# A change to a kernel

A Trainium2 kernel in Tile. Each change is traced through the code before it is run; then its result is given, and at the end why.

## The inputs

From the reference program:

~~~python
kernel_name = 'mk_macaron_d2_jaxref_r8_47e290'
~~~

The reference program's inputs, by name, type and shape:

~~~text
L0_attn_x: float32 [2, 1024, 128]
L0_attn_W_qkv: float32 [384, 128]
L0_attn_b_qkv: float32 [384]
L0_ffn_Win: float32 [128, 64]
L0_ffn_bin_: float32 [64]
L0_ffn_W1: float32 [64, 16]
L0_ffn_b1: float32 [64, 16]
L0_ffn_W2: float32 [64, 16]
L0_ffn_b2: float32 [64]
L0_ffn_Wout: float32 [64, 128]
L0_ffn_bout: float32 [128]
L1_attn_Wi_f: float32 [772, 128]
L1_attn_conv_w_f: float32 [512, 1, 4]
L1_attn_conv_b_f: float32 [512]
L1_attn_dt_bias_f: float32 [4]
L1_attn_A_log_f: float32 [4]
L1_attn_D_f: float32 [4]
L1_attn_norm_w_f: float32 [256]
L1_attn_Wo_f: float32 [128, 256]
L1_attn_Wi_b: float32 [772, 128]
L1_attn_conv_w_b: float32 [512, 1, 4]
L1_attn_conv_b_b: float32 [512]
L1_attn_dt_bias_b: float32 [4]
L1_attn_A_log_b: float32 [4]
L1_attn_D_b: float32 [4]
L1_attn_norm_w_b: float32 [256]
L1_attn_Wo_b: float32 [128, 256]
L1_ffn_gate_w: float32 [8, 128]
L1_ffn_w1: float32 [8, 128, 448]
L1_ffn_w2: float32 [8, 448, 128]
L1_ffn_w3: float32 [8, 128, 448]
~~~

## The kernel

This version passes the check below. Parts that the changes do not touch are left out, as marked.

~~~python
import math
from contextlib import ExitStack
from functools import partial
from itertools import chain
import numpy as np
import concourse.bass as bass
import concourse.tile as tile
from concourse import mybir
F32 = mybir.dt.float32
F32R = mybir.dt.float32r
I32 = mybir.dt.int32
AF = mybir.ActivationFunctionType
ALU = mybir.AluOpType
AX = mybir.AxisListType
PSUM = bass.MemoryType.PSUM
DRAM = bass.MemoryType.DRAM
B, T, D = 2, 1024, 128
NB = T // 128
E, CAP = 8, 320
NSLOT = E * CAP
FBS = (128, 128, 128, 64)
YB = 107
HOT = (6, 7)
WARM = 0
LOP = "PP"
KSE = "VAPP"
CHAIN = 3
NACT = 6
JORD = (4, 0, 5, 1, 6, 2, 7, 3)
EPS = 1e-5
SCALE = 1.0 / math.sqrt(8.0)
BOUND = 40.0
LG = "11"
YF = "00"
YA = "22"
HP = "00"
AHEAD, CVP, LB, LC = 1, 1, 4, 6
TICKS = 2
PRE1 = 16
BUFS = dict(**{"as": 1}, raw=2, yg=3, rd=3, L=2, cth=1, xdt=2, xde=2, zs=2, ym=3, H=2, yT=2, xb=2, Gm=2, avs=1, o=2, mxq=1, sh=1, shh=1, shl=1)
SLOTS = (dict(xT="0", xn="1", cc="23"), dict(xT="4", xn="5", cc="68", r="68", sg="9", P="012374"))
E0 = dict(M="012345")
G1 = dict(A="6", B="7")
E1 = dict(M=("234567", "234567", "23567"))
L0 = dict(C="0", Q="1", T="1", R="2", Z="2", Y="3")
L1 = dict(C="4", Q="5", T="5", R="6", Z="6", Y="7")
H0 = dict(A="1")
H1 = dict(A="5")
P1 = dict(A="7")
F0 = dict(M="0123456")
F1 = dict(M=("01234567", "01234567", "01234567", "012345"), O="67")
def _bc(ap, shape):
    return ap.broadcast_to(shape)
class Net:
    def __init__(self, ctx, tc, I, out, stages=6):
        self.tc, self.nc, self.I, self.out, self.stages = tc, tc.nc, I, out, stages
        ec = ctx.enter_context
        pool = lambda st, name, **k: st.enter_context(tc.tile_pool(name=name, bufs=1, reuse_waits="tile", **k))
        self.cst = ec(tc.tile_pool(name="cst", bufs=1))
        self.sm = ec(tc.tile_pool(name="sm", bufs=2))
        self.dr = ec(tc.tile_pool(name="dr", bufs=1, space=DRAM))
        self.wp = pool(ctx, "wp")
        k4 = pool(ctx, "k4")
        A = ExitStack()
        self.big = pool(A, "att")
        with ExitStack() as S:
            self.ps, self.k4 = pool(S, "psA", space=PSUM), pool(S, "k4A")
            self.phase((dict(t="0123456789abc"),) * 2, False, A="012", B="34567")
            self.setup()
            self.run(self.ffn0(0, weights=self.ffnw))
# ... lines 71 to 73 left out
            else:
                self.run(self.ffn0(1))
        self.k4 = k4
        if stages > 1:
            self.md = self.big2 = pool(A, "att2")
            with ExitStack() as S:
                self.ps = pool(S, "psB", space=PSUM)
                self.phase((dict(t="0123456"),) * 2, True, A="0", B="0")
                self.prep(0, 0)
                self.guard(0)
# ... lines 84 to 88 left out
        P = ExitStack()
        self.ps = pool(P, "psC", space=PSUM)
        self.phase(SLOTS, False)
        self.big, self.mw, self.md = pool(ctx, "rest"), pool(ctx, "mw"), pool(ctx, "mdB")
        if stages > 3:
            self.moew()
# ... lines 95 to 109 left out
        elif stages > 3:
            self.go(0, {}, self.gather(0))
            self.go(1, E1, chain(self.moe(1), self.gather(1)))
        for b, f in enumerate((F0, F1)):
            if stages > 5:
                self.go(b, f, self.moe(b, HOT if b else ()))
# ... lines 116 to 119 left out
    def go(self, b, banks, gen):
        self.banks[b] = banks
        for _ in gen:
            pass
    def store(self, b):
        for i in range(NB):
            self.nc.sync.dma_start(self.out[b, i * 128 : (i + 1) * 128, :], self.x[b][:, i, :])
            yield 0.2
    def early(self):
        if self.stages > 2:
            yield from self.ffn0(0, self.moe_pre if self.stages > 3 else None)
    def phase(self, slots, shadow, **banks):
        self.slots, self.shadow, self.banks, self.turn = slots, shadow, [banks, banks, {}, {}], {}
        self.wide = slots is SLOTS
        self.lnact = False
    @staticmethod
    def run(gen):
        for _ in gen:
            pass
    def pt(self, b, role, shape, name):
        q = self.banks[b].get(role) or self.banks[b]["M"]
        if not isinstance(q, str):
            q = q[min(self.step // 2, len(q) - 1)]
        k = self.turn[q] = self.turn.get(q, -1) + 1
        return self.ps.tile(shape, F32, name=name, tag="p" + q[k % len(q)], bufs=1)
    def t4(self, b, shape, name, role="t", dt=F32):
        q = self.slots[b].get(role) or self.slots[b]["t"]
        k = self.turn["s" + q] = self.turn.get("s" + q, -1) + 1
        c = q[k % len(q)]
        return (self.md if c in "789" and self.wide else self.k4).tile(shape, dt, name=name, tag="s" + c, bufs=1)
    def t1(self, b, shape, name, tag, dt=F32):
        return self.md.tile(shape, dt, name=name, tag=f"{tag}{b}", bufs=BUFS[tag])
    def ts(self, shape, name, b=0, dt=F32):
        n = math.prod(shape[1:])
        tag, bufs = ("ts1", 8) if n == 1 else ("ts16", 10) if n <= 16 else ("ts", 12)
        return self.sm.tile(shape, dt, name=name, tag=f"{tag}{b}", bufs=bufs)
    def ctile(self, name, shape, dt=F32):
        return self.cst.tile(shape, dt, name=name, tag=name)
    def cload(self, name, q=None, pool=None):
        ap = self.I[name]
        t = (pool or self.cst).tile(list(ap.shape), F32, name="c_" + name, tag="c_" + name)
        (q or self.nc.sync).dma_start(t, ap)
        return t
    def setup(self):
        nc, I = self.nc, self.I
        self.x, self.rt, self.lnout, self.lnh, self.ms, self.xc, self.cnt, self.sc, self.hot = [], {}, {}, {}, {}, {}, {}, {}, {}
        for b in range(B):
            self.x.append(self.ctile(f"x{b}", [128, NB, D]))
        self.loadx(0)
        self.fpk = self.wp.tile([128, 4, D], F32, name="fpk", tag="W2")
        self.win2 = self.fpk[:, 0]
# ... lines 171 to 176 left out
        nc.scalar.dma_start(self.bo, I["bout"])
        self.ident = c[:, 0:128]
        self.Ule = c[:, 128:256]
        self.Lge = c[:, 256:384]
# ... lines 181 to 187 left out
        self.slot = c[:, 756:762].rearrange("p (e j) -> p e j", e=2)
# ... lines 189 to 193 left out
        self.Xd = [self.dr.tile([NSLOT, D], F32, name=f"Xd{b}", tag=f"Xd{b}") for b in range(B)]
        self.vwd = self.dr.tile([len(HOT) * 2 * NB, 128], F32, name="vwd", tag="vwd")
        self.Yd = [self.dr.tile([NSLOT, D], F32, name=f"Yd{b}", tag=f"Yd{b}") for b in range(B)]
        self.gate = self.cload("gate", nc.scalar)
    def loadx(self, b):
        for h in range(2):
            rows = self.I["x"][b, h * 512 : (h + 1) * 512].rearrange("(i p) d -> p i d", p=128)
            self.nc.sync.dma_start(self.x[b][:, h * 4 : h * 4 + 4, :], rows)
    def warm(self):
        nc = self.nc
        z = self.t4(0, [128, 512], "z", dt=mybir.dt.bfloat16)
        nc.vector.memset(z, 0.0)
        for _ in range(WARM):
            nc.tensor.matmul(self.pt(0, "B", [128, 512], "pw"), z[:, 0:128], z, start=True, stop=True)
    def ffnw(self):
# ... lines 209 to 213 left out
        self.V = self.wp.tile([128, 8, D], F32, name="V", tag="W4")
        for j in range(8 - CHAIN):
            nc.gpsimd.tensor_scalar(self.V[:, j, :], wo2, self.w2c[:, j : j + 1], 0.5, ALU.mult, ALU.mult)
        pr = self.ctile("ffnpr", [128, 8])
        nc.vector.tensor_mul(pr, self.w2c, self.b1c)
# ... lines 219 to 229 left out
    def clear(self):
        nc = self.nc
        zz = self.t4(0, [128, 1024], "zz")
        nc.gpsimd.memset(zz, 0.0)
        for b in range(B):
            v = self.Xd[b].rearrange("(p r) d -> p (r d)", p=128)
            for s in range(0, 2560, 512):
                nc.sync.dma_start(v[:, s : s + 512], zz[:, 0:512])
            yield 1.0
    def mambaw(self):
        nc, I = self.nc, self.I
        self.wz = self.wp.tile([128, 512], F32, name="wz", tag="W2")
        nc.sync.dma_start(self.wz, I["wz"])
        nc.gpsimd.tensor_scalar(self.wz, self.wz, 0.5, 0.0, ALU.mult, ALU.add)
        self.wx = self.wp.tile([128, 2, 4, 128], F32, name="wx", tag="W4")
        nc.sync.dma_start(self.wx, I["wx"])
        self.wdt = self.cload("wdt", nc.sync, self.mw)
        mc = self.cload("mconv", nc.sync, self.mw)
        nc.vector.tensor_scalar(mc, mc, 0.5, None, ALU.mult)
        self.convw = mc[:, :, :, 0:4]
        self.convb = mc[:, :, :, 4:5]
        nw = self.cload("normw", nc.sync, self.mw)
        self.wo = self.cload("wo", nc.sync, self.mw)
        for d in range(2):
            for k in range(2):
                nc.vector.tensor_scalar(self.wo[:, d, k, :], self.wo[:, d, k, :], nw[:, d, k : k + 1], None, ALU.mult)
        hb = self.mw.tile([128, 2, 8], F32, name="hb", tag="hb")
        nc.sync.dma_start(hb, I["headp"].partition_broadcast(128))
        self.dtb = hb[:, 0, :]
        self.Abc = self.mw.tile([128, 8], F32, name="Abc", tag="Abc")
# ... lines 260 to 262 left out
        self.Dg = self.mw.tile([128, 4, 128], F32, name="Dg", tag="Dg")
# ... lines 264 to 267 left out
    def ln(self, b, h, half=False):
        nc = self.nc
        x = self.x[b]
        if self.lnh.get(b) is None:
            small = lambda name, w, n: self.sm.tile([128, NB] + w, F32, name=name, tag=f"{name}{b}", bufs=n)
# ... lines 273 to 279 left out
        xn, xT = self.lnout[b]
# ... lines 281 to 293 left out
        pt = self.pt(b, "A", [128, 512], "pt")
# ... lines 295 to 301 left out
        yield 1.0
    def proj(self, b, w, xT, n):
        ps = self.pt(b, "B", [128, 512], "proj")
        self.nc.tensor.matmul(ps, w, xT[:, n * 512 : (n + 1) * 512], start=True, stop=True)
        return ps
    def ffn0(self, b, then=None, weights=None):
# ... lines 308 to 316 left out
        xn, xT = self.lnout[b]
        x = self.x[b].rearrange("p i d -> p (i d)")
        for n in range(2):
# ... lines 320 to 336 left out
            else:
                nc.scalar.activation(s2, ps, AF.Identity, bias=self.bin2)
                po = self.pt(b, "B", [128, 4, D], "po")
                g, first = None, [True]
                def outs(r, w, last=False):
                    for i in range(4):
                        q = slice(i * 128, (i + 1) * 128)
                        nc.tensor.matmul(po[:, i, :], r[:, q], w, start=first[0], stop=last and i == 3)
                        first[0] = False
# ... lines 346 to 367 left out
    def attw(self):
# ... lines 369 to 371 left out
        self.bv = self.big.tile([128, D], F32, name="bv", tag="bv")
        nc.scalar.dma_start(self.bv, self.I["bv"].partition_broadcast(128))
        self.cs = self.cload("rope", nc.sync, self.big)
        qk = self.big.tile([128, 3, T], F32R, name="qk", tag="qk")
# ... lines 376 to 379 left out
        self.vaug = [self.big.tile([128, NB, 168], F32, name=f"va{b}", tag=f"va{b}") for b in range(B)]
# ... lines 381 to 383 left out
        self.shift = [self.dr.tile([32, T], F32, name=f"shift{b}", tag=f"shift{b}") for b in range(B)]
# ... lines 385 to 388 left out
    def flag(self):
# ... lines 390 to 404 left out
        fl = self.sm.tile([1, 1], I32, name="fl", tag="fl", bufs=1)
        nc.vector.tensor_scalar(fl, bm, (BOUND / (SCALE * (D + 1))) ** 2, None, ALU.is_gt)
        self.rv = nc.values_load(fl[0:1, 0:1], min_val=0, max_val=1)
    def qkv(self, b):
# ... lines 409 to 411 left out
        xn, xT = self.lnout[b]
        hl = [[self.big.tile([128, T], F32R, name="hl", tag="hl", bufs=8) for _ in range(2)] for _ in range(2)]
# ... lines 414 to 428 left out
                sub = nc.gpsimd.tensor_sub if self.shadow or LOP[t] == "P" else nc.vector.tensor_sub
# ... lines 430 to 444 left out
    def guard(self, b):
        nc, tc = self.nc, self.tc
        with tc.If(self.rv > 0):
            if True:
# ... lines 449 to 461 left out
                pm = self.pt(b, "A", [128, 128], "pm")
                nc.tensor.transpose(pm, mxq.rearrange("p h i -> p (h i)"), self.ident)
                sh = self.t1(b, [128, 128], "sh", "sh")
                nc.vector.tensor_scalar(sh, pm, -1.0, None, ALU.mult)
                shh = self.t1(b, [128, 128], "shh", "shh", F32R)
                shl = self.t1(b, [128, 128], "shl", "shl", F32R)
                nc.vector.tensor_copy(shh, sh)
                nc.vector.tensor_sub(shl, sh, shh.bitcast(F32))
                for h in range(16):
                    for t, s in enumerate((shh, shl)):
                        nc.sync.dma_start(
                            self.shift[b][2 * h + t, :].rearrange("(i q) -> i q", q=128),
                            s.bitcast(F32)[h * NB : (h + 1) * NB, :],
                        )
    def prep(self, b, hg):
        nc = self.nc
        qhl, khl = self.split[b]
        qS, kst = self.qS[hg % 2], self.kst
        src = slice(hg * 32, hg * 32 + 32)
        for t, (iq, ik) in enumerate(((0, 0), (0, 1), (1, 0))):
            dst = slice(t * 32, t * 32 + 32)
            nc.sync.dma_start(kst.bitcast(F32)[dst, :], khl[ik][src, :])
            nc.sync.dma_start(qS.bitcast(F32)[dst, :], qhl[iq][src, :])
        kS = self.big2.tile([128, 4, T], F32R, name="kS", tag="kS", bufs=2)
        for h in range(4):
            if (b or hg) or KSE[h] == "P":
                nc.gpsimd.tensor_scalar(kS[:, h, :], kst.bitcast(F32), self.hsel[:, h : h + 1], 1.0, ALU.mult, ALU.mult)
            elif KSE[h] == "A":
                nc.scalar.activation(kS[:, h, :], kst.bitcast(F32), AF.Copy, scale=self.hsel[:, h : h + 1])
            else:
                nc.vector.tensor_scalar(kS[:, h, :], kst.bitcast(F32), self.hsel[:, h : h + 1], None, ALU.mult)
        self.ready = qS, kS
    def shifts(self, b, hg):
        self.nc.sync.dma_start(self.ready[0].bitcast(F32)[96:104, :], self.shift[b][hg * 8 : hg * 8 + 8, :])
        return self.ready
    def attn(self, b, side):
        nc, tc = self.nc, self.tc
        va = self.vaug[b]
        S = {0: self.shifts(b, 0)}
        U = [(hg, n, kb) for hg in range(4) for n in range(2) for kb in range(NB)]
        P, av = {}, {}
        def scores(u):
            hg, n, kb = U[u]
            qS, kS = S[hg]
            P[u] = self.big2.tile([128, 4, 512], F32, name="P", tag="P", bufs=2)
            for pr in range(2):
                sc = self.ps.tile([128, 2, 512], F32, name="sc", tag="p2", bufs=3)
# ... lines 509 to 517 left out
        def values(u):
            hg, n, kb = U[u]
            if kb == 0:
                av[hg, n] = self.ps.tile([128, 512], F32, name="av", tag="av", bufs=1)
            p = P.pop(u)
            for h in range(4):
                c0 = (hg * 4 + h) * 9
                nc.tensor.matmul(
# ... lines 526 to 529 left out
                    stop=(kb == NB - 1),
                    tile_position=(0, h * 32),
                )
            if kb == NB - 1:
                avs = self.t1(b, [128, 512], "avs", "avs")
                nc.vector.tensor_copy(avs, av[hg, n])
                av[hg, n] = avs
        def finish(u):
            hg, n, kb = U[u]
            avs = av.pop((hg, n))
            pT = self.ps.tile([128, 2, 512], F32, name="pT", tag="p2", bufs=3)
            pT = pT[:, 0, :].rearrange("p (j h c) -> p j h c", j=4, h=4)
            for j in range(4):
                nc.tensor.transpose(pT[:, j].rearrange("p h c -> p (h c)"), avs[:, j * 128 : (j + 1) * 128], self.ident)
            rin = self.sm.tile([128, 4, 4, 1], F32, name="rin", tag="rin", bufs=2)
            nc.vector.reciprocal(rin, pT[:, :, :, 8:9])
            o = self.t1(b, [128, 4, 4, 8], "o", "o")
            nc.vector.tensor_tensor(o, pT[:, :, :, 0:8], _bc(rin, [128, 4, 4, 8]), ALU.mult)
            xs = self.x[b][:, n * 4 : n * 4 + 4, hg * 32 : hg * 32 + 32]
            nc.vector.tensor_add(xs, xs, o.rearrange("p j h c -> p j (h c)"))
        p0 = tc.cur_priority
        with tc.manual_schedule(engines={mybir.EngineType.PE, mybir.EngineType.Activation}):
            for u in range(len(U) + 2):
                if u < len(U):
                    hg, n, kb = U[u]
                    if n == 0 and kb == 2 and hg < 3:
                        self.prep(b, hg + 1)
                        S[hg + 1] = self.shifts(b, hg + 1)
                    scores(u)
                if 0 <= u - 1 < len(U):
                    values(u - 1)
                if u >= 2 and U[u - 2][2] == NB - 1:
                    finish(u - 2)
        with tc.high_priority(offset=tc.cur_priority - p0):
            self.run(side)
    def moew(self):
        nc = self.nc
        self.w13h, self.w13l = [], []
        self.w2 = self.big.tile([128, E, 4, D], F32, name="w2", tag="w2")
        nc.sync.dma_start(self.w2[:, :, 0:3, :], self.I["w2a"])
        for q in range(2):
            nc.sync.dma_start(self.w2[64 * q : 64 * q + 64, q::2, 3, :], self.I["w2b"][:, q::2])
        for e in range(E):
            t = self.big.tile([128, 2, 896], F32R, name="w13", tag=f"w13{e}")
            h, l = t[:, 0], t[:, 1]
            for k, c0 in enumerate(range(0, 896, 256)):
                c1 = min(c0 + 256, 896)
                raw = self.t1(1, [128, c1 - c0], "raw", ("xdt", "xde", "zs")[(4 * e + k) % 3])
                nc.sync.dma_start(raw, self.I["w13"][:, e, c0:c1])
                hk, lk = h[:, c0:c1], l[:, c0:c1]
                r0 = 64 * (e % 2)
                halves = ((), (), ((0, 128),), ((r0, r0 + 64),))[k]
                if k == 0:
                    nc.scalar.activation(hk, raw, AF.Copy, scale=0.5)
                    nc.vector.scalar_tensor_tensor(lk, raw, 0.5, hk.bitcast(F32), ALU.mult, ALU.subtract)
                else:
                    for p, q in halves:
                        nc.gpsimd.tensor_scalar(raw[:, p:q], raw[:, p:q], 0.5, 0.0, ALU.mult, ALU.add)
                    nc.scalar.activation(hk, raw, AF.Copy)
                    nc.vector.tensor_sub(lk, raw, hk.bitcast(F32))
            self.w13h.append(h), self.w13l.append(l)
    def route(self, b, h, hot):
        lim = float(hot[0] * CAP if hot else NSLOT)
        nc = self.nc
        xT = self.lnout[b, h]
        sh3 = [128, 4, E]
        pl = self.pt(b, "A", sh3, "pl")
        for i in range(4):
            nc.tensor.matmul(pl[:, i, :], xT[:, i * 128 : (i + 1) * 128], self.gate, start=True, stop=True)
        st = lambda name, shape=sh3, dt=F32: self.ts(shape, name, b, dt)
        mx = st("lmx", [128, 4, 1])
        nc.vector.tensor_reduce(mx, pl, AX.X, ALU.max)
        lg = st("lg")
        nc.vector.tensor_tensor(lg, pl, _bc(mx, sh3), ALU.subtract)
        yield 1.0
        ex = st("ex")
        nc.scalar.activation(ex, lg, AF.Exp)
        sme = st("sme", [128, 4, 1])
        nc.vector.tensor_reduce(sme, ex, AX.X, ALU.add)
        nc.vector.reciprocal(sme, sme)
        p = st("p")
        nc.vector.tensor_tensor(p, ex, _bc(sme, sh3), ALU.mult)
        desc = self.desc.rearrange("p (i e) -> p i e", e=E)
        ohs, ms = [], []
        cur = p
        for k in range(2):
# ... lines 616 to 623 left out
            nc.vector.tensor_tensor(oh, eq, _bc(mm, sh3), ALU.is_equal)
            ohs.append(oh), ms.append(m)
            if k == 0:
                cur = st("p2")
                nc.vector.scalar_tensor_tensor(cur, oh, -2.0, p, ALU.mult, ALU.add)
        small = lambda name, w, dt=F32, n=1: self.sm.tile([128] + w, dt, name=name, tag=f"{name}{b}", bufs=n)
# ... lines 630 to 634 left out
        M = st("M", [128, E, 4])
# ... lines 636 to 640 left out
        pp = self.pt(b, "A", [128, E * 4], "pp")
        nc.tensor.matmul(pp, self.Um1, Mf, start=True, stop=False)
        if h == 1:
            tot = st("tot", [128, E, 4])
            nc.vector.tensor_tensor(tot, inc, _bc(self.cnt[b][:, :, 3:4], [128, E, 4]), ALU.add)
            inc = tot
        nc.tensor.matmul(pp, self.ones, inc.rearrange("p e i -> p (e i)"), start=False, stop=True)
        big = st("big", [128, E * 4])
        nc.vector.tensor_scalar(big, pp, CAP + 0.5, 1e6, ALU.is_gt, ALU.mult)
        v = st("v", [128, E * 4])
        nc.vector.tensor_add(v, pp, self.soff)
        nc.vector.tensor_add(v, v, big)
        yield 1.0
        vv = v.rearrange("p (e i) -> p i e", i=4)
        q = slice(h * 4, h * 4 + 4)
        d = st("d", [128, 2, 4])
        for k in range(2):
# ... lines 658 to 664 left out
        if hot:
            dk, mk = self.hot[b]
            nc.gpsimd.tensor_copy(dk[:, :, q], d)
            for k in range(2):
                nc.gpsimd.tensor_scalar(mk[:, k, q], ms[k].rearrange("p i o -> p (i o)"), 0.5, 0.0, ALU.mult, ALU.add)
            dw = st("dw", [128, 2, 4])
        else:
# ... lines 672 to 677 left out
    def onehot(self, b, hot):
        nc = self.nc
        dk, mk = self.hot[b]
        vw = self.ts([128, len(hot), 2, NB], "vw", b)
        for n, e in enumerate(hot):
            a = self.ts([128, 2, NB], "hota", b)
            nc.vector.tensor_scalar(a, dk, float(e * CAP), None, ALU.is_ge)
            nc.vector.scalar_tensor_tensor(a, dk, float((e + 1) * CAP), a, ALU.is_lt, ALU.mult)
            for c, m in enumerate((dk, mk)):
                t = self.ts([128, 2, NB], "hott", b)
                nc.vector.tensor_mul(t, a, m)
                nc.vector.tensor_add(vw[:, n, c, :], t[:, 0], t[:, 1])
        w = len(hot) * 2 * NB
        pv = self.pt(b, "M", [w, 128], "pvw")
        nc.tensor.transpose(pv, vw.rearrange("p n c i -> p (n c i)"), self.ident)
        row = self.t1(b, [w, 128], "vwT", "yT")
        nc.vector.tensor_copy(row, pv)
        nc.sync.dma_start(self.vwd, row)
        rows = self.vwd.rearrange("(n c h i) t -> n c h (i t)", n=len(hot), c=2, h=2)
        P = self.P = {e: [self.t4(b, [YB, T], "P", "P") for _ in range(3)] for e in hot}
        loads = [(n, h) for n in range(len(hot)) for h in range(2)]
        vu = {}
        def load(n, h):
            vu[n, h] = [self.t1(0, [YB, 512], "vb", tag) for tag in ("rd", "L")]
            for c, t in enumerate(vu[n, h]):
                nc.sync.dma_start(t, rows[n, c, h].partition_broadcast(YB))
        load(*loads[0])
        yield
        for k, (n, h) in enumerate(loads):
            v, u = vu[n, h]
            if k + 1 < len(loads):
                load(*loads[k + 1])
            for j in range(3):
                o = P[hot[n]][j][:, h * 512 : (h + 1) * 512]
                ins = nc.vector.tensor_scalar(o, v, self.slot[:YB, n, j : j + 1], None, ALU.is_equal)
                self.tc.keep_in_program_order(ins)
                nc.gpsimd.tensor_mul(o, o, u)
                yield
    def moe_pre(self, b, h, hot=(), full=False):
        nc, tc = self.nc, self.tc
        yield from self.ln(b, h, not full)
        yield from self.route(b, h, hot)
        xn = self.lnout[b][0]
        ix = self.rt[b][0]
        if h == 0:
            self.sc[b] = []
        for i in range(h * 4, h * 4 + 4):
            for k in range(2):
                ins = nc.gpsimd.indirect_dma_start(
                    out=self.Xd[b],
                    out_offset=bass.IndirectOffsetOnAxis(ap=ix[:, k, i : i + 1], axis=0),
                    in_=xn[:, i, :],
                    in_offset=None,
                    bounds_check=NSLOT - 1,
                    oob_is_err=False,
                )
                for q in self.sc[b]:
                    tc.declare_no_dep(ins.ins, q.ins, reason="the rows of a scatter are disjoint")
                self.sc[b].append(ins)
            yield 2.2
    def moe(self, b, hot=()):
        nc = self.nc
        xs, gs = {}, {}
        def mm(ps, e, c0, n=128):
            w = slice(c0, c0 + n)
            wh, wl, (xh, xl) = self.w13h[e], self.w13l[e], xs[e]
            nc.tensor.matmul(ps, wh[:, w], xh, start=True, stop=False)
            nc.tensor.matmul(ps, wh[:, w], xl, start=False, stop=False)
            nc.tensor.matmul(ps, wl[:, w], xh, start=False, stop=True)
        def gated(th, u, p1, p3):
            nc.scalar.activation(th, p1, AF.Tanh)
            nc.vector.scalar_tensor_tensor(u, th, 1.0, p3, ALU.add, ALU.mult)
            nc.vector.tensor_mul(u, u, p1)
        def block(e, f):
            p1, p3 = self.pt(b, "M", [128, CAP], "ph1"), self.pt(b, "M", [128, CAP], "ph3")
            mm(p1, e, (0, 128, 512)[f])
            mm(p3, e, (256, 384, 640)[f])
            u = self.t1(b, [128, CAP], "u", ("xdt", "xde", "zs")[f])
            gated(self.t1(b, [128, CAP], "th", "ym"), u, p1, p3)
            gs.setdefault(e, []).append(u)
        def tail(e):
            p = self.pt(b, "M", [128, CAP], "pht")
            mm(p, e, 768)
            th = self.t1(b, [128, CAP], "th", "ym")
            if e % 2 == 0:
                gs["t"] = self.t1(b, [128, CAP], "u", "H")
            u = gs["t"]
            gs[e].append(u)
            r, q = slice(64 * (e % 2), 64 * (e % 2) + 64), slice(64 - 64 * (e % 2), 128 - 64 * (e % 2))
            gated(th[r], u[r], p[r], p[q])
        self.step = 0
        self.xload(b, 0, xs)
        side = self.onehot(b, hot) if hot else iter(())
        for e in range(E):
            self.step = e
            block(e, 0)
            if e != 1:
                next(side, None)
            yield 1.4
            if e > 0:
                self.yout(b, e - 1, gs, hot)
            if hot and e == hot[0]:
                yield from self.gather(b)
            if e < E - 1:
                self.xload(b, e + 1, xs)
            yield 2.0
            for f in (1, 2):
                block(e, f)
                if e > 0:
                    next(side, None)
                yield 1.4
            tail(e)
            yield 0.7
        self.yout(b, E - 1, gs, hot)
        if hot:
            for h in range(2):
# ... lines 794 to 796 left out
    def gather(self, b, blocks=range(NB)):
# ... lines 798 to 800 left out
        for i in blocks:
            for k in range(2):
                yg = self.t1(b, [128, D], "yg", "yg")
                nc.gpsimd.indirect_dma_start(
                    out=yg,
                    out_offset=None,
                    in_=Yd,
                    in_offset=bass.IndirectOffsetOnAxis(ap=ixg[:, k, i : i + 1], axis=0),
                    bounds_check=NSLOT - 1,
                    oob_is_err=False,
                )
                xi = self.x[b][:, i, :]
                nc.vector.scalar_tensor_tensor(xi, yg, wk[:, k, i : i + 1], xi, ALU.mult, ALU.add)
            yield 2.2
    def xload(self, b, e, xs):
        nc = self.nc
        Xd = self.Xd[b]
        r0 = e * CAP
        xd = self.t1(b, [YB, 3, D], "xd", "rd")
        nc.sync.dma_start(xd[:, 0:2, :], Xd[r0 : r0 + 2 * YB, :].rearrange("(j p) d -> p j d", p=YB))
        nc.sync.dma_start(xd[:, 2, :], Xd[r0 + CAP - YB : r0 + CAP, :])
        px = self.pt(b, "X", [128, CAP], "px")
        for j in range(3):
            s0 = min(j * YB, CAP - YB)
            nc.tensor.transpose(px[:, s0 : s0 + YB], xd[:, j, :], self.ident[:YB, :YB])
        hl = self.t4(b, [128, 2, CAP], "xhl", "cc", F32R)
        xh, xl = hl[:, 0], hl[:, 1]
        nc.scalar.activation(xh, px, AF.Copy)
        nc.vector.tensor_sub(xl, px, xh.bitcast(F32))
        xs[e] = xh, xl
    def yout(self, b, e, gs, hot=()):
        nc = self.nc
        Yd = self.Yd[b]
        py = self.pt(b, "X", [YB, 3, D], "py")
        for j in range(3):
            s0 = min(j * YB, CAP - YB)
            sl = slice(s0, s0 + YB)
            for f in range(3):
                nc.tensor.matmul(py[:, j, :], gs[e][f][:, sl], self.w2[:, e, f, :], start=(f == 0), stop=False)
            r0 = 64 * (e % 2)
            nc.tensor.matmul(
                py[:, j, :],
                gs[e][3][r0 : r0 + 64, sl],
                self.w2[r0 : r0 + 64, e, 3, :],
                start=False,
                stop=True,
                tile_position=(r0, 0),
            )
        y = self.t1(b, [YB, 3, D], "y", "L")
        nc.scalar.copy(y, py)
        if e in hot:
            if e == hot[0]:
                self.acc = [self.pt(b, "O", [128, 4, D], "acc") for _ in range(2)]
            for h in range(2):
                for i in range(4):
                    for j in range(3):
                        q = h * 512 + i * 128
                        nc.tensor.matmul(
                            self.acc[h][:, i, :],
                            self.P[e][j][:, q : q + 128],
                            y[:, j, :],
                            start=(e == hot[0] and i + j == 0),
                            stop=(e == hot[-1] and i == 3 and j == 2),
                        )
            return
        r0 = e * CAP
        nc.sync.dma_start(Yd[r0 : r0 + 2 * YB, :].rearrange("(j p) d -> p j d", p=YB), y[:, 0:2, :])
        nc.sync.dma_start(Yd[r0 + 2 * YB : r0 + CAP, :], y[3 * YB - CAP :, 2, :])
    def conv(self, d, qt, xT):
        nc = self.nc
        W = T // 4
        cc = self.t4(d, [128, 4, W], "cc", "cc")
        t0 = qt * W
        edge = qt == (0 if d == 0 else 3)
        w0, wn = (t0, W) if edge else (t0 - 3 if d == 0 else t0, W + 3)
        o0 = t0 - w0
        for j in range(4):
            ps = self.pt(2 + d, "C", [128, wn], "pcv")
            nc.tensor.matmul(ps, self.wx[:, d, j, :], xT[:, w0 : w0 + wn], start=True, stop=True)
            c = cc[:, j, :]
            cw = self.convw[:, d, j]
            nc.scalar.activation(c, ps[:, o0 : o0 + W], AF.Identity, bias=self.convb[:, d, j], scale=cw[:, 3:4])
# ... lines 883 to 891 left out
            if j % 2:
                th = self.t1(d, [128, 2, W], "cth", "rd")
                c = cc[:, j - 1 : j + 1, :]
                nc.scalar.activation(th, c, AF.Tanh)
                nc.vector.scalar_tensor_tensor(c, th, 1.0, c, ALU.add, ALU.mult)
        return cc
    def steps(self, b, n):
        nc, sm = self.nc, self.sm
        xT = self.lnout[b][1]
        sh = [128, NB, 8]
        mt = lambda name, shape, dt=F32: sm.tile(shape, dt, name=name, tag=f"{name}{b}", bufs=1)
        if self.ms.get(b) is None:
            self.ms[b] = mt("dt", sh), mt("dA", sh), mt("ee", [128, 3, 2, NB, 4])
        dt, dA, ee = self.ms[b]
        hh = [128, 4, 8]
        k = slice(n * 4, n * 4 + 4)
        pd = self.pt(b, "A", hh, "pd")
        for i in range(4):
            c = n * 4 + i
            nc.tensor.matmul(pd[:, i, :], xT[:, c * 128 : (c + 1) * 128], self.wdt, start=True, stop=True)
        v = self.ts(hh, "dv", b)
        nc.vector.tensor_tensor(v, pd, _bc(self.dtb.unsqueeze(1), hh), ALU.add)
# ... lines 914 to 928 left out
        nc.vector.scalar_tensor_tensor(q, q, 2.0, z, ALU.add, ALU.mult)
        nc.vector.scalar_tensor_tensor(dt[:, k], v, 0.0, q, ALU.max, ALU.add)
        nc.vector.tensor_tensor(dA[:, k], dt[:, k], _bc(self.Abc.unsqueeze(1), hh), ALU.mult)
        yield 4.0
        pc = self.pt(b, "A", [128, 3, 2, 4, 4], "pc")
# ... lines 934 to 940 left out
        for d in range(2):
            nc.vector.tensor_mul(ee[:, 1, d, k], ee[:, 1, d, k], dt[:, k, 4 * d : 4 * d + 4])
        yield 1.0
    def rates(self, d, a, msk):
        four = [128, 4, 128]
        rd = self.t1(d, four, "rd", "rd")
        self.nc.gpsimd.tensor_tensor(rd, _bc(msk.unsqueeze(1), four), _bc(a.unsqueeze(2), four), ALU.mult)
        return rd
    def prelude(self, b):
        self.ms[b] = None
        for h in (1, 0):
            yield from self.gather(b, range(h * 4 + 3, h * 4 - 1, -1))
            yield from self.ln(b, h)
            yield from self.steps(b, h)
    def post(self, b, hot=()):
        for h in range(2):
            yield from self.moe_pre(b, h, hot, True)
    def scan(self, post):
# ... lines 959 to 961 left out
        H = [None, None]
        A, Bs = {}, {}
        def on(flags, d):
            return flags[d] == "1"
        def ch(i, d):
            return i if d == 0 else NB - 1 - i
        def part_a(b, i, d):
# ... lines 969 to 984 left out
            L = self.t1(d, [128, 4, 128], "L", "L")
# ... lines 986 to 1048 left out
        def part_c(b, i, d):
            ci = ch(i, d)
            yf, rs = Bs.pop((b, i, d))
            pT = self.pt(2 + d, "T", [128, 3, 128], "pTm")
            for j in range(2):
                nc.tensor.transpose(pT[:, j, :], yf[:, j * 128 : (j + 1) * 128], self.ident)
            yT = self.t1(d, [128, 2, 128], "yT", "yT")
            nc.scalar.copy(yT, pT[:, 0:2, :])
            for j in range(2):
                nc.tensor.matmul(pT[:, 2, :], yT[:, j, :], self.wo[:, d, j, :], start=(j == 0), stop=(j == 1))
            xi = self.x[b][:, ci, :]
            nc.vector.scalar_tensor_tensor(xi, pT[:, 2, :], rs, xi, ALU.mult, ALU.add)
        S = [(b, i, d) for b in range(B) for i in range(NB) for d in (1, 0)]
        def cv(k):
            if k < len(S):
                b, i, d = S[k]
                q = ch(i, d) // 2
                xc[b, d, q] = self.conv(d, q, self.lnout[b][1])
        sides = [self.prelude(1)]
        def tick():
            for _ in range(TICKS):
                if sides and next(sides[0], None) is None:
                    sides.pop(0)
        for k in range(0, 4 * AHEAD, 4):
            cv(k)
            cv(k + 1)
        for k in range(len(S) + LC):
# ... lines 1076 to 1079 left out
            if 0 <= k - LC:
                part_c(*S[k - LC])
                if k - LC == len(S) // 2 - 1 and post:
                    sides.append(self.post(0))
                    self.banks[0] = H0
            if 0 <= k - LB < len(S):
# ... lines 1086 to 1094 left out
def _consts():
    f = np.float32
    i = np.arange(128)
    k, m = i[:, None], i[None, :]
    ident = (k == m).astype(f)
    ule = (k <= m).astype(f)
    lge = (k >= m).astype(f)
# ... lines 1102 to 1107 left out
    desc = np.broadcast_to((8 - np.arange(32) % 8).astype(f), (128, 32))
    soff = np.broadcast_to(((np.arange(32) // 4) * CAP - 1).astype(f), (128, 32))
    row = np.where(i < 96, (i % 32) // 8, np.where(i < 104, (i - 96) // 2, 9))
    hsel = (row[:, None] == np.arange(4)[None, :]).astype(f)
    s0 = np.array([0, YB, CAP - YB])
    slot = np.array(HOT)[None, :, None] * CAP + s0[None, None, :] + i[:, None, None]
    slot[: 3 * YB - CAP, :, 2] = -1
    slot = slot.reshape(128, 6).astype(f)
    return np.concatenate([kgt, klt], 1), np.concatenate([ident, ule, lge, um1, ones, headm, scanm, desc, soff, hsel, slot], 1)
def _rope():
    f = np.float32
    freqs = (f(1.0) / np.power(f(10000.0), np.arange(0, 8, 2, dtype=f) / f(8))).astype(f)
    ang = (np.arange(T, dtype=f)[:, None] * freqs[None, :]).astype(f)
    cos, sin = np.cos(ang).astype(f), np.sin(ang).astype(f)
    ch = np.arange(128)
    i = (ch % 8) // 2
    c = cos[:, i].T
    s = sin[:, i].T * np.where(ch % 2 == 0, f(-1), f(1))[:, None]
    return np.stack([c, s], 1).astype(f)
def _arrays(inp):
    g = {k: np.asarray(v) for k, v in inp.items()}
    A = {}
# ... lines 1130 to 1132 left out
    Win, Wout = g["L0_ffn_Win"], g["L0_ffn_Wout"]
    A["win2"] = np.concatenate([Win, Win], 1)
    two = lambda a: np.concatenate([a[:, :8], a[:, 8:]], 0)
    b = g["L0_ffn_bin_"][:, None]
    b2 = g["L0_ffn_b2"][:, None]
    A["ffnc"] = np.concatenate(
        [
            np.concatenate([b, b], 0),
            two(g["L0_ffn_W1"]),
            two(g["L0_ffn_b1"]),
            two(g["L0_ffn_W2"]),
            np.concatenate([b2, np.zeros_like(b2)], 0),
        ],
        1,
    )
    A["wout2"] = np.concatenate([Wout, Wout], 0)
    A["bout"] = g["L0_ffn_bout"][None]
    W, bb = g["L0_attn_W_qkv"], g["L0_attn_b_qkv"]
    sw = np.arange(128) ^ 1
    q, k, v = W[:128], W[128:256], W[256:]
    A["wqkv"] = np.stack([q.T, q[sw].T, k.T, k[sw].T, v.T], 1)
    A["bqk"] = np.stack([bb[:128], bb[:128][sw], bb[128:256], bb[128:256][sw]], 1)
    A["bqkrow"] = bb[None, :256]
    A["bv"] = bb[256:]
    A["gate"] = g["L1_ffn_gate_w"].T
    w1, w3 = g["L1_ffn_w1"], g["L1_ffn_w3"]
    tail = np.stack([w1[:, :, 384:], w3[:, :, 384:]], 2)
    tail[1::2] = tail[1::2, :, ::-1]
    blocks = [w1[:, :, :256], w3[:, :, :256], w1[:, :, 256:384], w3[:, :, 256:384], tail.reshape(E, D, 128)]
    A["w13"] = np.concatenate(blocks, 2).transpose(1, 0, 2)
    w2 = g["L1_ffn_w2"]
    A["w2a"] = w2[:, :384].reshape(E, 3, 128, D).transpose(2, 0, 1, 3)
    A["w2b"] = w2[:, 384:].transpose(1, 0, 2)
    Wi = [g["L1_attn_Wi_f"], g["L1_attn_Wi_b"]]
    A["wz"] = np.concatenate([w[:256].T for w in Wi], 1)
    A["wx"] = np.stack([w[256:768].T.reshape(128, 4, 128) for w in Wi], 1)
    A["wdt"] = np.concatenate([w[768:].T for w in Wi], 1)
    cv = []
    for s in "fb":
        w = g[f"L1_attn_conv_w_{s}"].reshape(4, 128, 4)
        c = g[f"L1_attn_conv_b_{s}"].reshape(4, 128, 1)
        cv.append(np.concatenate([w, c], 2).transpose(1, 0, 2))
    A["mconv"] = np.stack(cv, 1)
    A["normw"] = np.stack([g[f"L1_attn_norm_w_{s}"].reshape(2, 128).T for s in "fb"], 1)
    A["wo"] = np.stack([g[f"L1_attn_Wo_{s}"].T.reshape(2, 128, 128).transpose(1, 0, 2) for s in "fb"], 1)
    A["headp"] = np.stack([np.concatenate([g[f"L1_attn_{n}_{s}"] for s in "fb"]) for n in ("dt_bias", "A_log")], 0)
    A["dcol"] = np.concatenate([np.repeat(g[f"L1_attn_D_{s}"], 64).reshape(2, 128).T for s in "fb"], 1)
    return {k: np.ascontiguousarray(v) for k, v in A.items()}
def build(nc, arrays, stages=6):
    I = {
        k: nc.dram_tensor(f"in_{k}_dram", v.shape, mybir.dt.from_np(v.dtype), kind="ExternalInput").ap()
        for k, v in arrays.items()
    }
    out = nc.dram_tensor("out_0_dram", (B, T, D), F32, kind="ExternalOutput").ap()
    with tile.TileContext(nc, schedule_with_timeline_sim=True) as tc, ExitStack() as ctx:
        Net(ctx, tc, I, out, stages)
def kernel(**inputs):
    import concourse.bacc as bacc
    from concourse.bass_utils import run_bass_kernel_spmd
    A = _arrays(inputs)
    nc = bacc.Bacc("TRN2", target_bir_lowering=False, num_devices=1)
    build(nc, A)
    r = run_bass_kernel_spmd(nc, [{f"in_{k}_dram": v for k, v in A.items()}], core_ids=[0])
    return r.results[0]["out_0_dram"]
~~~

## The check

Each version is built for the chip and then run in the instruction-level simulator with its race detector on. The run must end, and the outputs must be finite and agree with the reference within bounds. A version can fail by a data race, a semaphore race, a deadlock, NaN or inf, wrong values, a read of memory that it has not written, or a refusal by the build. The simulator fills memory that was never written with NaN and refuses most reads of bytes that still belong to an earlier tile. Tile gives a tile its slot at its first write; tiles of one tag take their slots in the order in which the code first writes them, while other ready work may be reordered; a deadlock over slots is found when the kernel is built.

## Change 1, to the kernel above

~~~diff
--- before.py
+++ after.py
@@ -32,13 +32,15 @@
 BOUND = 40.0
 LG = "11"
 YF = "00"
-YA = "22"
+YA = "11"
+GL = "PVPV"
+YT = "A"
 HP = "00"
 AHEAD, CVP, LB, LC = 1, 1, 4, 6
 TICKS = 2
 PRE1 = 16
 BUFS = dict(**{"as": 1}, raw=2, yg=3, rd=3, L=2, cth=1, xdt=2, xde=2, zs=2, ym=3, H=2, yT=2, xb=2, Gm=2, avs=1, o=2, mxq=1, sh=1, shh=1, shl=1)
-SLOTS = (dict(xT="0", xn="1", cc="23"), dict(xT="4", xn="5", cc="68", r="68", sg="9", P="012374"))
+SLOTS = (dict(xT="0", xn="1", cc="23"), dict(xT="4", xn="1", cc="56", r="56", sg="2", P="012356"))
 E0 = dict(M="012345")
 G1 = dict(A="6", B="7")
 E1 = dict(M=("234567", "234567", "23567"))
@@ -146,7 +148,7 @@
         q = self.slots[b].get(role) or self.slots[b]["t"]
         k = self.turn["s" + q] = self.turn.get("s" + q, -1) + 1
         c = q[k % len(q)]
-        return (self.md if c in "789" and self.wide else self.k4).tile(shape, dt, name=name, tag="s" + c, bufs=1)
+        return self.k4.tile(shape, dt, name=name, tag="s" + c, bufs=1)
     def t1(self, b, shape, name, tag, dt=F32):
         return self.md.tile(shape, dt, name=name, tag=f"{tag}{b}", bufs=BUFS[tag])
     def ts(self, shape, name, b=0, dt=F32):
@@ -565,10 +567,7 @@
     def moew(self):
         nc = self.nc
         self.w13h, self.w13l = [], []
-        self.w2 = self.big.tile([128, E, 4, D], F32, name="w2", tag="w2")
-        nc.sync.dma_start(self.w2[:, :, 0:3, :], self.I["w2a"])
-        for q in range(2):
-            nc.sync.dma_start(self.w2[64 * q : 64 * q + 64, q::2, 3, :], self.I["w2b"][:, q::2])
+        self.w2 = self.big.tile([128, E // 2, 7, 2, D], F32R, name="w2", tag="w2")
         for e in range(E):
             t = self.big.tile([128, 2, 896], F32R, name="w13", tag=f"w13{e}")
             h, l = t[:, 0], t[:, 1]
@@ -588,6 +587,17 @@
                     nc.scalar.activation(hk, raw, AF.Copy)
                     nc.vector.tensor_sub(lk, raw, hk.bitcast(F32))
             self.w13h.append(h), self.w13l.append(l)
+            if e % 2:
+                for q in range(2):
+                    self.wsplit(e // 2, q)
+    def wsplit(self, p, q):
+        nc = self.nc
+        n = 4 - q
+        raw = self.t1(1, [128, n, D], "raw", ("L", "rd")[q])
+        nc.sync.dma_start(raw, self.I["w2"][:, p, 4 * q : 4 * q + n, :])
+        hi, lo = (self.w2[:, p, 4 * q : 4 * q + n, t, :] for t in range(2))
+        nc.scalar.activation(hi, raw, AF.Copy)
+        nc.gpsimd.tensor_sub(lo, raw, hi.bitcast(F32))
     def route(self, b, h, hot):
         lim = float(hot[0] * CAP if hot else NSLOT)
         nc = self.nc
@@ -744,27 +754,29 @@
             nc.tensor.matmul(ps, wh[:, w], xh, start=True, stop=False)
             nc.tensor.matmul(ps, wh[:, w], xl, start=False, stop=False)
             nc.tensor.matmul(ps, wl[:, w], xh, start=False, stop=True)
-        def gated(th, u, p1, p3):
+        def gated(f, th, uh, ul, p1, p3):
             nc.scalar.activation(th, p1, AF.Tanh)
-            nc.vector.scalar_tensor_tensor(u, th, 1.0, p3, ALU.add, ALU.mult)
-            nc.vector.tensor_mul(u, u, p1)
+            nc.vector.scalar_tensor_tensor(th, th, 1.0, p3, ALU.add, ALU.mult)
+            nc.vector.tensor_mul(th, th, p1)
+            nc.scalar.activation(uh, th, AF.Copy)
+            (nc.gpsimd if GL[f] == "P" else nc.vector).tensor_sub(ul, th, uh.bitcast(F32))
         def block(e, f):
             p1, p3 = self.pt(b, "M", [128, CAP], "ph1"), self.pt(b, "M", [128, CAP], "ph3")
             mm(p1, e, (0, 128, 512)[f])
             mm(p3, e, (256, 384, 640)[f])
-            u = self.t1(b, [128, CAP], "u", ("xdt", "xde", "zs")[f])
-            gated(self.t1(b, [128, CAP], "th", "ym"), u, p1, p3)
-            gs.setdefault(e, []).append(u)
+            uh, ul = (self.t1(c, [128, CAP], "u", ("xdt", "xde", "zs")[f], F32R) for c in range(2))
+            gated(f, self.t1(b, [128, CAP], "th", "ym"), uh, ul, p1, p3)
+            gs.setdefault(e, []).append((uh, ul))
         def tail(e):
             p = self.pt(b, "M", [128, CAP], "pht")
             mm(p, e, 768)
             th = self.t1(b, [128, CAP], "th", "ym")
             if e % 2 == 0:
-                gs["t"] = self.t1(b, [128, CAP], "u", "H")
-            u = gs["t"]
-            gs[e].append(u)
+                gs["t"] = [self.t1(c, [128, CAP], "u", "H", F32R) for c in range(2)]
+            uh, ul = gs["t"]
             r, q = slice(64 * (e % 2), 64 * (e % 2) + 64), slice(64 - 64 * (e % 2), 128 - 64 * (e % 2))
-            gated(th[r], u[r], p[r], p[q])
+            gated(3, th[r], uh[r], ul[r], p[r], p[q])
+            gs[e].append((uh[r], ul[r]))
         self.step = 0
         self.xload(b, 0, xs)
         side = self.onehot(b, hot) if hot else iter(())
@@ -831,21 +843,20 @@
     def yout(self, b, e, gs, hot=()):
         nc = self.nc
         Yd = self.Yd[b]
+        pT = self.pt(b, "X", [128, CAP], "pyT")
+        p, q = e // 2, e % 2
+        r = slice(64 * q, 64 * q + 64)
+        for f, (uh, ul) in enumerate(gs.pop(e)):
+            wh, wl = (self.w2[r, p, 6, t, :] if f == 3 else self.w2[:, p, 3 * q + f, t, :] for t in range(2))
+            for k, (w, u) in enumerate(((wh, uh), (wh, ul), (wl, uh))):
+                pos = dict(tile_position=(64 * q, 0)) if f == 3 else {}
+                nc.tensor.matmul(pT, w, u, start=(f + k == 0), stop=(f == 3 and k == 2), **pos)
+        yT = self.t1(b, [128, CAP], "yTe", "ym")
+        (nc.scalar.copy if YT == "A" else nc.vector.tensor_copy)(yT, pT)
         py = self.pt(b, "X", [YB, 3, D], "py")
         for j in range(3):
             s0 = min(j * YB, CAP - YB)
-            sl = slice(s0, s0 + YB)
-            for f in range(3):
-                nc.tensor.matmul(py[:, j, :], gs[e][f][:, sl], self.w2[:, e, f, :], start=(f == 0), stop=False)
-            r0 = 64 * (e % 2)
-            nc.tensor.matmul(
-                py[:, j, :],
-                gs[e][3][r0 : r0 + 64, sl],
-                self.w2[r0 : r0 + 64, e, 3, :],
-                start=False,
-                stop=True,
-                tile_position=(r0, 0),
-            )
+            nc.tensor.transpose(py[:, j, :], yT[:, s0 : s0 + YB], self.ident)
         y = self.t1(b, [YB, 3, D], "y", "L")
         nc.scalar.copy(y, py)
         if e in hot:
@@ -1161,8 +1172,8 @@
     blocks = [w1[:, :, :256], w3[:, :, :256], w1[:, :, 256:384], w3[:, :, 256:384], tail.reshape(E, D, 128)]
     A["w13"] = np.concatenate(blocks, 2).transpose(1, 0, 2)
     w2 = g["L1_ffn_w2"]
-    A["w2a"] = w2[:, :384].reshape(E, 3, 128, D).transpose(2, 0, 1, 3)
-    A["w2b"] = w2[:, 384:].transpose(1, 0, 2)
+    main = w2[:, :384].reshape(E // 2, 6, 128, D)
+    A["w2"] = np.concatenate([main, w2[:, 384:].reshape(E // 2, 1, 128, D)], 1).transpose(2, 0, 1, 3)
     Wi = [g["L1_attn_Wi_f"], g["L1_attn_Wi_b"]]
     A["wz"] = np.concatenate([w[:256].T for w in Wi], 1)
     A["wx"] = np.stack([w[256:768].T.reshape(128, 4, 128) for w in Wi], 1)
~~~

### Trace

1. The diff in order.
 - Constants: `YA` goes from "22" to "11"; `GL` and `YT` are new. `SLOTS[1]` changes: xn "5"→"1", cc "68"→"56", r "68"→"56", sg "9"→"2", P "012374"→"012356".
 - `t4`: every slot tag now lies in `self.k4`; the `self.md` branch for 7, 8, 9 goes.
 - `moew`: `w2` becomes a [128, 4, 7, 2, 128] F32R tile, filled by `wsplit` through staging tags L1 and rd1.
 - `gated`, `block`, `tail`: th is rewritten in place, then split to uh and ul, on tags xdt, xde, zs, H of both c=0 and c=1.
 - `yout`: pT [128, 320] in PSUM, copied to yT (tag ym), then three transposes into py.
 - `_arrays`: `w2` replaces `w2a` and `w2b`.

2. `w2` layout. `main = w2[:, :384].reshape(E // 2, 6, 128, D)` makes index 3*(e%2)+f for pair e//2. The tail [8, 64, 128] reshaped to (4, 1, 128, 128) puts even e on partitions 0..63 and odd e on 64..127. `yout` reads `self.w2[:, p, 3 * q + f, t, :]` and `self.w2[r, p, 6, t, :]` with r at 64q. For e=0 that is rows 0..2 and tail 0..63; for e=7, p=3, rows 3..5 and tail 64..127. `wsplit` covers 4*0..3 and 4..6, so all seven are written. The indices agree.

3. `wsplit` operands. raw is at most [128, 4, 128], 2 KiB per partition, the size of the L and rd tiles seen in `part_a` and `rates`. `nc.gpsimd.tensor_sub(lo, raw, hi.bitcast(F32))` has SBUF operands only, legal for GpSimd, which the Trainium skill's PSUM page bars from PSUM. DMA fills raw before both readers. Closed.

4. `gated`. th is written by Tanh, then `scalar_tensor_tensor(th, th, 1.0, p3, ...)` and `tensor_mul(th, th, p1)` each take one PSUM tensor, which the PSUM page allows for VectorE. uh comes from ScalarE, and ul from th and uh in SBUF. The value is (tanh+1)·p3·p1, as before. For the tail, th[r], uh[r], ul[r] are the 64 rows of that parity, and the list receives `(uh[r], ul[r])`, written just above. Closed.

5. `yout` arithmetic. `matmul(pT, w, u)` has w stationary [K, 128] and u moving [K, 320], giving [128, 320]; 1280 bytes fit one 2 KiB bank. start is true only for f=k=0 and stop only for f=3, k=2. Transposing `yT[:, s0 : s0 + 107]` gives [107, 128], matching `py[:, j, :]`; s0 is 0, 107, 213. py is 1536 bytes. Shapes close.

6. Do the u tags clash between the two parities or batches? Each tag has two buffers and `block` takes one tile from each of xdt0 and xdt1 per e. `yout(e-1)` reads u of e-1 after `block(e, 0)`, so two live tiles per tag at most. H holds one pair while e, e+1 run, and a second pair when e=2 begins; two buffers suffice. `moe(0)` and `moe(1)` run one after the other in the printed `for b, f` loop. Closed.

7. Shared slot s1 for xn of both batches: `prelude(1)` is placed in `sides` before `post(0)`, and `post(1)` is not shown. The `ln` lines that allocate xn are left out, so this is set aside.

8. Now the P slots. `onehot(1, (6, 7))` makes `{e: [self.t4(b, [YB, T], "P", "P") for _ in range(3)] for e in hot}`. With "012356" the turn starts at 0 and gives P[6] = s0, s1, s2 and P[7] = s3, s5, s6, each `bufs=1`. Only `SLOTS[1]` has the role P, and only b=1 is hot, so no other use advances that turn.

9. Which tiles in the same generator use s5 and s6? `xload` does `hl = self.t4(b, [128, 2, CAP], "xhl", "cc", F32R)`, and for b=1 cc is now "56". Before the change the hot tiles had 0, 1, 2, 3, 7, 4 and cc had 6, 8, which do not meet. The question is whether P[7] is written only after the last xhl is finished.

10. Run the side generator. At e=0 the `next` after `block(0, 0)` performs the allocation and the first load. The f loop at e=0 skips. At e=1 the first is skipped and two follow: steps 0, 1. At e=2 steps 2, 3, 4. At e=3 steps 5, 6, 7. At e=4 steps 8, 9, 10. At e=5 step 11. Steps 0..5 belong to P[6] (n=0, h=0 and 1); step 6 is P[7][0], step 7 is P[7][1], step 8 is P[7][2].

11. Place the xloads. `xload(1, e + 1)` comes after `block(e, 0)` and its `next`. At e=3: step 5, then xload(4), then steps 6 and 7; step 7 first writes P[7][1] in s5. At e=4: `block(4, 0)`, step 8 first writes P[7][2] in s6, then `yout(3)`, then xload(5). So xload(5), whichever of s5 and s6 its turn gives, is a first write behind a P[7] tile of the same tag.

12. When does P[7] release its slot? Its last reader is `self.P[e][j][:, q : q + 128]` in `yout(7)`, called after the expert loop. That matmul also needs y of expert 7, which needs `gs[7]`, which comes from `mm` on xs[7], loaded by xload(7).

13. Close the loop: xload(5)'s xhl waits for the release of P[7][1] or P[7][2]; that release waits for `yout(7)`. xload(6) takes the other of the two slots and is held likewise; xload(7) comes back to xload(5)'s slot and must follow xload(5). `yout(7)` needs xload(7). A cycle follows.

14. Could reordering avoid it? One tag's tiles are first written in code order, so P[7][1] and P[7][2] precede xload(5) in their slots. The one write of P[7] cannot be pushed past. Lines 116 to 119 come after this call in the loop, and `SLOTS` is printed, so nothing left out alters the two strings "56" and "012356".

15. Weighing. The layout, splits and PSUM groups trace through. The slot cycle over s5 and s6 in `moe(1, HOT)` is independent of timing and would be met when slots are allocated at build. The forecast is a deadlock over slots.

Verdict before the run: it deadlocks (chance of passing: 3 in 100).

### Result

The version deadlocked.

~~~text
DeadlockException: Deadlock detected!
Tile xhl_11783 (needed by I-11784, InstActivation from kernel.py::840) is waiting for a slot of tag 's6' of pool 'k4' (bufs=1); all of that tag's slots are held by P_11373.
Tile pyT_11852 (needed by I-11853, InstMatmult from kernel.py::853) is waiting for a slot of tag 'p4' of pool 'psC' (bufs=1); all of that tag's slots are held by px_11779.
Tile xhl_11882 (needed by I-11883, InstActivation from kernel.py::840) is waiting for a slot of tag 's5' of pool 'k4' (bufs=1); all of that tag's slots are held by P_11372.
If the tiles on a line above must be live at the same time, raise bufs= for their tag or give some of them another tag.
  line 1205, in kernel: build(nc, A)
  line 1198, in build: with tile.TileContext(nc, schedule_with_timeline_sim=True) as tc, ExitStack() as ctx:
~~~

## Trying a fix

Steps 11 to 13 found it: P_11373 and P_11372, the last two tiles of P[7], hold s6 and s5 against xhl_11783 and xhl_11882. px_11779, which xhl_11783 would read, keeps p4 from pyT_11852. P needs six slots, so of seven only one remains for xhl.

~~~diff
--- before.py
+++ after.py
@@ -41,5 +41,5 @@
 PRE1 = 16
 BUFS = dict(**{"as": 1}, raw=2, yg=3, rd=3, L=2, cth=1, xdt=2, xde=2, zs=2, ym=3, H=2, yT=2, xb=2, Gm=2, avs=1, o=2, mxq=1, sh=1, shh=1, shl=1)
-SLOTS = (dict(xT="0", xn="1", cc="23"), dict(xT="4", xn="1", cc="56", r="56", sg="2", P="012356"))
+SLOTS = (dict(xT="0", xn="1", cc="23", xh="23"), dict(xT="4", xn="1", cc="56", r="56", sg="2", xh="5", P="012346"))
 E0 = dict(M="012345")
 G1 = dict(A="6", B="7")
@@ -836,5 +836,5 @@
             s0 = min(j * YB, CAP - YB)
             nc.tensor.transpose(px[:, s0 : s0 + YB], xd[:, j, :], self.ident[:YB, :YB])
-        hl = self.t4(b, [128, 2, CAP], "xhl", "cc", F32R)
+        hl = self.t4(b, [128, 2, CAP], "xhl", "xh", F32R)
         xh, xl = hl[:, 0], hl[:, 1]
         nc.scalar.activation(xh, px, AF.Copy)
~~~

P now takes s0, s1, s2, s3, s4, s6, and batch 1's xhl only s5, so the cycle is cut. No slot grows. The risk is the single xhl slot: px of e+1 stays until tail(e) ends, but only five PSUM tiles come between and the smallest M rotation has six banks. The xT in s4 should be dead by then. A later fault of the new yout or of the shared xn and sg slots may still have been hidden. Chance of passing: 80 in 100.

The patched version deadlocked.

~~~text
DeadlockException: Deadlock detected!
Tile pht_6930 (needed by I-6931, InstMatmult from kernel.py::754) is waiting for a slot of tag 'p7' of pool 'psC' (bufs=1); all of that tag's slots are held by px_6891.
Tile xhl_6895 (needed by I-6896, InstActivation from kernel.py::840) is waiting for a slot of tag 's5' of pool 'k4' (bufs=1); all of that tag's slots are held by xhl_6804.
Tile pcv_7449 (needed by I-7450, InstMatmult from kernel.py::890) is waiting for a slot of tag 'p4' of pool 'psC' (bufs=1); all of that tag's slots are held by pcv_7443.
Tile pcv_8074 (needed by I-8075, InstMatmult from kernel.py::890) is waiting for a slot of tag 'p0' of pool 'psC' (bufs=1); all of that tag's slots are held by pcv_8068.
Tile cc_8067 (needed by I-8070, InstActivation from kernel.py::893) is waiting for a slot of tag 's2' of pool 'k4' (bufs=1); all of that tag's slots are held by cc_7473.
[cut]
~~~

### A second try, on top of the first

The first cause stands, since P held s5 and s6; its patch fell short, because xh="5" also narrowed the early, non-hot moe(1), which likely runs with E1. There M is "23567" from step 4 on: five banks, not the six forecast. After px_6891 on p7 come ph1, ph3, ph1, ph3 and pht, so pht_6930 is due on p7 again. px_6891 stays until xhl_6895 is written; that waits for s5, held by xhl_6804, whose last reader is the mm into pht_6930. The pcv and cc_8067 lines likely only follow; the message is cut, so P's lines cannot be judged from it. Two xhl slots are needed where no P is live, one beside P. Letting xload choose by hot restores "56" early and leaves E1's bank split alone.

~~~diff
--- before.py
+++ after.py
@@ -41,5 +41,5 @@
 PRE1 = 16
 BUFS = dict(**{"as": 1}, raw=2, yg=3, rd=3, L=2, cth=1, xdt=2, xde=2, zs=2, ym=3, H=2, yT=2, xb=2, Gm=2, avs=1, o=2, mxq=1, sh=1, shh=1, shl=1)
-SLOTS = (dict(xT="0", xn="1", cc="23", xh="23"), dict(xT="4", xn="1", cc="56", r="56", sg="2", xh="5", P="012346"))
+SLOTS = (dict(xT="0", xn="1", cc="23"), dict(xT="4", xn="1", cc="56", r="56", sg="2", xh="5", P="012346"))
 E0 = dict(M="012345")
 G1 = dict(A="6", B="7")
@@ -779,5 +779,5 @@
             gs[e].append((uh[r], ul[r]))
         self.step = 0
-        self.xload(b, 0, xs)
+        self.xload(b, 0, xs, hot)
         side = self.onehot(b, hot) if hot else iter(())
         for e in range(E):
@@ -792,5 +792,5 @@
                 yield from self.gather(b)
             if e < E - 1:
-                self.xload(b, e + 1, xs)
+                self.xload(b, e + 1, xs, hot)
             yield 2.0
             for f in (1, 2):
@@ -825,5 +825,5 @@
                 nc.vector.scalar_tensor_tensor(xi, yg, wk[:, k, i : i + 1], xi, ALU.mult, ALU.add)
             yield 2.2
-    def xload(self, b, e, xs):
+    def xload(self, b, e, xs, hot=()):
         nc = self.nc
         Xd = self.Xd[b]
@@ -836,5 +836,5 @@
             s0 = min(j * YB, CAP - YB)
             nc.tensor.transpose(px[:, s0 : s0 + YB], xd[:, j, :], self.ident[:YB, :YB])
-        hl = self.t4(b, [128, 2, CAP], "xhl", "xh", F32R)
+        hl = self.t4(b, [128, 2, CAP], "xhl", "xh" if hot else "cc", F32R)
         xh, xl = hl[:, 0], hl[:, 1]
         nc.scalar.activation(xh, px, AF.Copy)
~~~

Non-hot calls get back the two slots with which the unpatched version's message named no early tile. The hot call keeps s5 alone: F1 rotates eight banks in steps 0 to 5 and six in steps 6 and 7, and px is followed by five tiles before tail(e) frees xhl, so no bank returns too soon. P stays off s5. What remains is a fault behind the deadlock, such as a race or wrong values around the shared s1 and s2, in left-out lines. Chance of passing: 85 in 100.

The patched version passed the check.

The run confirms that both slot cycles are gone, in the simulator only; the patched version was not run on a chip. The patch cures the fault. It gives up the overlap of two `xhl` tiles in the hot `moe(1)`, while `P` takes s4 in place of s5. The `hot` argument at the first `xload` was not tested alone. "Two xhl slots are needed where no P is live" is too strong: one does where `M` rotates six banks. That the early call runs with `E1` rests on left-out lines.

## Why change 1 failed

The rule that decides the first deadlock, a slot at the first write and first writes in code order within a tag, comes from the check's text; the one slot per tag is `bufs=1` in `t4`. Before the change `P="012374"` and `cc="68"` shared no slot.

The second deadlock has its own rule, from the same text. With a single `xhl` slot, expert e+1's `px` keeps its bank until `tail(e)` has read expert e's `xhl`. So the five PSUM tiles written between that `px` and the end of `tail(e)` must all have other banks, which takes a rotation of at least six. The third string of `E1` has five. With two `xhl` slots the load of e+1 waits only for the readers of e-1, and five banks do not close this cycle.

On a chip. The build stops while the instructions are being ordered, so no program exists and nothing reaches a chip.

The trace in hindsight. Steps 8 to 13 decided it, and they hold: the slot strings, the generator steps counted against the loads, and the late reader in `yout(7)`.

Step 6 is false in "a second pair when e=2 begins": the H pair is taken in `tail(2)`, the last call of that trip. Step 14 is false in "The one write of P[7]": each of its tiles gets four, an `is_equal` and a `tensor_mul` for each of two halves; the slot is taken at the first.

Step 14's remark on the unprinted lines after the call is a guess. Step 7 left open the shared xn slot s1 because lines are left out; the patched version keeps `xn="1"` for both batches and passes.

To carry over. When slot strings are renumbered so that roles share single-buffer tags, list for each shared tag the first writes in code order, and check that no long-lived tile precedes one whose use its last reader needs. When a repair takes a buffer from a role, repeat the check for every call of it, under each call's bank rotation.
